# A change to a kernel

A Trainium2 kernel in raw Bass. Each change is traced through the code before it is run; then its result is given, and at the end why.

## The inputs

The reference program's inputs, by name, type and shape:

~~~text
x: float32 [6250, 16]
src: int32 [200000]
dst: int32 [200000]
edge_attr_16: float32 [200000, 16]
edge_weight: float32 [200000]
L2_gnn_W_msg: float32 [16, 256]
L2_gnn_b_msg: float32 [256]
L2_gnn_W_attn: float32 [16, 256]
L2_gnn_b_attn: float32 [256]
L3_gnn_W1: float32 [16, 32]
L3_gnn_b1: float32 [32]
L3_gnn_W2: float32 [32, 64]
L3_gnn_b2: float32 [64]
L3_gnn_W3: float32 [64, 128]
L3_gnn_b3: float32 [128]
L3_gnn_Wl1: float32 [128, 64]
L3_gnn_bl1: float32 [64]
L3_gnn_Wl2: float32 [64, 32]
L3_gnn_bl2: float32 [32]
L3_gnn_Wl3: float32 [32, 16]
L3_gnn_bl3: float32 [16]
~~~

## The kernel

This version passes the check below. Parts that the changes do not touch are left out, as marked.

~~~python
from contextlib import ExitStack
import concourse.bass as bass
from concourse import mybir
P = 128
# ... lines 5 to 10 stand in the diff
SLOTS = 8
EPS = 1e-5
BIG = 2e38
PAD_SCORE = -1e30
class SelfOrder:
    def __init__(self, eng, sem, base=0):
        self.eng, self.sem, self.n, self.i, self.per = eng, sem, base, None, 0
    def enter(self, i, per):
        self.i, self.per, self.start = i, per, self.n
# ... lines 20 to 27 left out
def hold(eng, sem, value):
    eng.wait_ge(sem, value)
    eng.nop(nofuse=True)
def bc(ap, axis, n):
    ap = ap.unsqueeze(axis)
    shape = list(ap.shape)
    shape[axis] = n
    return ap.broadcast_to(shape)
def gnn_program(nc, x, src, dst, edge_attr, edge_weight, W_msg, b_msg, W_attn, b_attn,
                W1, b1, W2, b2, W3, b3, Wl1, bl1, Wl2, bl2, Wl3, bl3, out):
    N, F = x.shape
    E = src.shape[0]
    A = -(-N // P)
    NP = A * P
# ... lines 42 to 44 left out
    U = 3
    TILES = -(-(OCTETS + NP) // P)
# ... lines 47 to 49 left out
    C = F * F
    AH = NP // 8
    EP = 125
# ... lines 53 to 58 stand in the diff
    ONES0 = len(ATTR_PARTS) * F
    PAD0 = ONES0 + 3
    KX = PAD0 + 1
    REC = 3 * C
    assert E % SLOTS == 0 and E % EP == 0 and EC % (2 * HG) == 0 and EC % (2 * CH) == 0 and F == 16 and C == 256
    dram = lambda name, shape, dt=F32: nc.dram_tensor(name, shape, dt).ap()
    info_d = dram("node_info", (NP, 4))
    h1_d, h2_d = dram("h1", (NP, F)), dram("h2", (NP, F))
    first_h_d = dram("first_edges_h", (E + NP, F))
# ... lines 68 to 73 stand in the diff
    by_part = lambda v: v.rearrange("(p c) -> p c", p=EP)
    nodes = lambda d: d.rearrange("(a b) f -> b a f", b=P)
    top = ExitStack()
    with top:
        n_names = [0]
        def alloc(ctx):
            def sb(name, shape, dt=F32):
                n_names[0] += 1
                return ctx.enter_context(nc.sbuf_tensor(f"{name}_{n_names[0]}", shape, dt))
            def ps(name, shape, dt=F32):
                n_names[0] += 1
                return ctx.enter_context(nc.psum_tensor(f"{name}_{n_names[0]}", shape, dt))
            return sb, ps
        def sem(name):
            return top.enter_context(nc.semaphore(name))
        sb, _ = alloc(top)
        iota = sb("iota", [P, AH])
        part = sb("part", [P, 1])
        ident = sb("ident", [P, P])
        ident_h = sb("ident_h", [P, P], BF16)
        before = sb("before", [P, P])
# ... lines 95 to 102 left out
        src_e = sb("src_e", [P, EC + 2 * CH], I32)
# ... lines 104 to 113 left out
        dinv = sb("dinv", [P, A])
        dinv_node = sb("dinv_node", [P, A])
# ... lines 116 to 122 stand in the diff
        n_landed = [0] * RING
        def mend_index(order, to, n_first, part, length, spare, some, alone):
# ... lines 125 to 131 left out
        def carry_over(order, last, whole, carry, width, n, bufs, sems, turn):
            tail, whole_t, carry_t, shifted, psT, psN, psC = bufs
# ... lines 134 to 144 left out
        def carry_over_pe(pe, last, whole, width, n, bufs, sems, turn):
            tail, whole_t, carry_t, shifted, psT, psN, psC = bufs
            s_end, s_endT, s_car, s_carT = sems
            pe.wait_ge(s_end, turn + 1)
            nc.tensor.transpose(psT[0:width, 0:n], last[0:n, :], ident[0:n, 0:n])
            nc.tensor.transpose(psN[0:width, 0:n], whole[0:n, 0:1].broadcast_to([n, width]),
                                ident[0:n, 0:n]).then_inc(s_endT, 1)
            pe.wait_ge(s_car, turn + 1)
            nc.tensor.transpose(psC[0:n, 0:width], shifted[:, 0:n], ident[0:width, 0:width]).then_inc(s_carT, 1)
        def edge_sums(name, width, table):
# ... lines 155 to 160 stand in the diff
                vals = sb("vals", [P, 2, ch, width])
                sums = sb("sums", [P, 2, ch, width])
                idx = sb("idx", [P, 2, CH], I32)
# ... lines 164 to 182 stand in the diff
                    if table is not None:
# ... lines 184 to 190 stand in the diff
                    for k in range(2):
                        pool.wait_ge(s_w[k], w0 + 16 * (nch // 2 + 1))
                    pool.wait_ge(s_blanked, turn * 16 + 16)
                    nc.gpsimd.indirect_dma_start(mended[0:EP, :], None, R,
                                                 bass.IndirectOffsetOnAxis(mend_e[0:EP, 0:1], 0)).then_inc(s_old, 16)
                    pool.wait_ge(s_new, turn + 1)
                    nc.gpsimd.indirect_dma_start(R, bass.IndirectOffsetOnAxis(mend_e[0:EP, 0:1], 0),
                                                 mended[0:EP, :], None).then_inc(s_mended, 16)
                    pool.wait_ge(s_mended, turn * 16 + 16)
                @block.sync
                def _(sp):
                    sp.wait_ge(s_blank, turn + 1)
# ... lines 203 to 208 stand in the diff
                                sp.dma_start(vals[0:EP, k, :, :],
# ... lines 210 to 217 stand in the diff
                    nc.vector.memset(blank[:, :], 0.0).then_inc(s_blank, 1)
                    order(nc.vector.memset(last[:, :], 0.0))
                    for k in range(2):
# ... lines 221 to 230 stand in the diff
                                for f8 in range(8):
                                    f = bass.ds(g * 8 + f8, 1)
# ... lines 233 to 237 left out
                            if table is not None:
                                nc.vector.tensor_copy(idx[0:EP, k, :],
                                                      src_e[0:EP, bass.ds(n * CH + 2 * CH, CH)]).then_inc(s_free, 1)
                            order(nc.vector.memset(tick[:, :], 0.0))
                            nc.vector.tensor_copy(last[0:EP, :], sums[0:EP, k, ch - 1, :]).then_inc(s_sum, 1)
                            hold(dve, s_sum, n + (sum0 + 1))
                        order.leave(nch // 2)
                    carry_over(order, last, whole_e, carry, width, EP, bufs, sems, turn)
                    dve.wait_ge(s_old, turn * 16 + 16)
                    nc.vector.tensor_tensor(mended[0:EP, :], mended[0:EP, :], carry[0:EP, :], ALU.add).then_inc(s_new, 1)
# ... lines 248 to 253 stand in the diff
            with ctx:
                sb, _ = alloc(ctx)
# ... lines 256 to 258 left out
                iters = A // RING
# ... lines 260 to 263 left out
                def _(pool):
                    with pool.Fori(0, iters) as i:
                        for j in range(RING):
                            hold(pool, idx_ready, i * RING + (base + j + 1))
                            nc.gpsimd.indirect_dma_start(
                                ring[:, j, :], None, table,
                                bass.IndirectOffsetOnAxis(idx[:, j:j + 1], 0)).then_inc(landed[j], 16)
# ... lines 271 to 291 left out
        ctx = ExitStack()
# ... lines 293 to 326 left out
            def _(pool):
                nc.gpsimd.iota(iota_i[:, :], [[1, AH]], 0, 0)
                nc.gpsimd.iota(part_i[:, :], [[0, 1]], 0, 1)
                nc.gpsimd.iota(nid_i[:, :], [[P, A]], 0, 1).then_inc(s_iota, 1)
# ... lines 331 to 404 left out
                hot_t = sb("hot_t", [P, 2, TILES])
                p_of = sb("p_of", [P, A])
                t_of = sb("t_of", [P, A])
                tab = sb("tab", [P, A, 4])
# ... lines 409 to 424 left out
                def _(pool):
                    nc.gpsimd.iota(p245_i[:, :], [[TILES, P + 1]], 0, 0).then_inc(s_i, 1)
# ... lines 427 to 500 left out
                def _(sp):
                    sp.wait_ge(s_tab, 1)
                    sp.dma_start(nodes(info_d), tab[:, :, :]).then_inc(s_tabw, 16)
                    sp.wait_ge(s_tabw, 16)
# ... lines 505 to 532 left out
                def _(pool):
                    nc.gpsimd.iota(rid_i[:, :], [[1, TILES]], 0, TILES).then_inc(s_r, 1)
                    run(pool)
# ... lines 536 to 567 left out
                def _(pool):
                    run(pool)
# ... lines 570 to 591 left out
        def normalise(order, act_sem, act_done, act_n, sbufs, table):
            mean, var, sq = sbufs
# ... lines 594 to 601 left out
            nc.vector.engine_nop().then_inc(act_sem, 1)
            dve.wait_ge(act_done, act_n)
            nc.vector.reciprocal(dinv[:, :], var[:, 1, :])
            order(nc.vector.reciprocal(mean[:, :], var[:, 0, :]))
# ... lines 606 to 641 stand in the diff
            (cnt,) = more
            order(nc.vector.tensor_scalar(cnt[:, :], deg[:, :], 1.0, None, ALU.max))
# ... lines 644 to 650 stand in the diff
            by_src = ps("by_src", [P, 2, 512])
            halves = ((0, 512), (512, AH - 512))
            GC = 8
# ... lines 654 to 657 left out
            with ctx:
# ... lines 659 to 669 left out
                def _(sp):
                    sp.wait_ge(s_zero, 1)
                    flat = first_h_d[0:E, :].rearrange("(p g c) f -> p g (c f)", p=EP, g=8)
                    for g in range(8):
                        sp.dma_start(flat[:, g, :], zeros[0:EP, :]).then_inc(s_clear, 16)
# ... lines 675 to 689 left out
                def _(dve):
# ... lines 691 to 702 left out
                    with dve.Fori(0, A // RING - 1) as i:
                        for j in range(RING):
# ... lines 705 to 707 left out
                            nc.vector.tensor_copy(rows[:, j:j + 1, :], table[:, a, :]).then_inc(s_put, 1)
                    steps["dve"] = order.n
            ctx = ExitStack()
            with ctx:
                sb, _ = alloc(ctx)
# ... lines 713 to 719 stand in the diff
                hd = sb("hd", [P, CH, F])
                num, den = sb("num", [P, CH, F]), sb("den", [P, CH, F])
# ... lines 722 to 727 left out
                s_lhs, s_hot, s_mm = sem("msgs_ready"), sem("hot_src_ready"), sem("scattered")
                s_z, s_wt = sem("zeros_ready"), sem("weight_in")
                s_hs, s_fh = [sem(f"src_h_in{k}") for k in range(2)], [sem(f"first_h_in{k}") for k in range(2)]
                s_free, s_fill = sem("src_h_used"), sem("dst_h_filled")
                block = ctx.enter_context(nc.Block())
                @block.gpsimd
                def _(pool):
                    with pool.Fori(0, NCH // 2) as i:
                        for k in range(2):
                            hold(pool, s_free, i * 2 + (k + 1))
                            for c in range(CH):
                                nc.gpsimd.indirect_dma_start(
                                    hs[0:EP, k, c, :], None, h1_d,
                                    bass.IndirectOffsetOnAxis(idx[0:EP, k, c:c + 1], 0)).then_inc(s_hs[k], 16)
                @block.sync
                def _(sp):
                    sp.dma_start(weight[0:EP, :], by_part(edge_weight)).then_inc(s_wt, 16)
                    rows = first_h_d[0:E, :].rearrange("(p c) f -> p c f", p=EP)
                    with sp.Fori(0, NCH // 2) as i:
                        for k in range(2):
                            n = i * 2 + k
                            hold(sp, s_fill, n + 1)
                            sp.dma_start(first_h[0:EP, k, :, :], rows[:, bass.ds(n * CH, CH), :]).then_inc(s_fh[k], 16)
# ... lines 751 to 810 left out
                def _(pe):
# ... lines 812 to 815 left out
                    with pe.Fori(0, NCH // 2) as i:
                        for kg in range(2 * GROUPS):
                            hold(pe, s_lhs, i * (2 * GROUPS) + (kg + 1))
                            for c in range(GC):
# ... lines 820 to 825 left out
                                last.then_inc(s_mm, 1)
                    for h, (h0, hn) in enumerate(halves):
                        nc.tensor.matmul(by_src[:, h, 0:hn], zero[:, 0:P], zero[:, 0:hn], start=False, stop=True,
                                         skip_group_check=True)
# ... lines 830 to 836 stand in the diff
                s_fl, s_tr, s_tc, s_w = sem("flat"), sem("turned"), sem("turned_copied"), sem("sums_written")
                block = ctx.enter_context(nc.Block())
                @block.vector
                def _(dve):
                    nc.vector.tensor_copy(flat[:, 0:512], by_src[:, 0, :])
                    nc.vector.tensor_copy(flat[:, 512:AH], by_src[:, 1, 0:AH - 512]).then_inc(s_fl, 1)
                    for c in range(7):
                        dve.wait_ge(s_tr, c + 1)
                        nc.vector.tensor_copy(turned[:, c, :], psT[c % 2][0:AC, 0:P]).then_inc(s_tc, 1)
                @block.tensor
                def _(pe):
                    pe.wait_ge(s_fl, 1)
                    for c in range(7):
                        if c >= 2:
                            pe.wait_ge(s_tc, c - 1)
                        nc.tensor.transpose(psT[c % 2][0:AC, 0:P], flat[:, c * AC:(c + 1) * AC], ident[:, :]).then_inc(s_tr, 1)
                @block.sync
                def _(sp):
                    sp.wait_ge(s_tc, 7)
                    sp.dma_start(s1_d.rearrange("(c q) w -> q c w", c=7), turned[:, :, :]).then_inc(s_w, 16)
                    sp.wait_ge(s_w, 16)
                    sp.dma_start(node_sums[:, :, :],
                                 s1_d.rearrange("h (l f) -> (h l) f", f=F).rearrange("(a b) f -> b a f", b=P)).then_inc(s_w, 16)
                    sp.wait_ge(s_w, 32)
        def add_layer1(order, more):
            u, v = more
            order(nc.vector.tensor_scalar(u[:, :, :], table[:, :, :], -0.2, 1.0, ALU.mult, ALU.add))
            order(nc.vector.tensor_tensor(u[:, :, :], u[:, :, :], table[:, :, :], ALU.mult))
            order(nc.vector.tensor_scalar(v[:, :, :], table[:, :, :], -1.0, None, ALU.add))
# ... lines 866 to 872 stand in the diff
            rec = [sb(f"rec{j}", [P, REC]) for j in range(U)]
            sums_of = lambda r: r[:, 0:2 * C]
            max_of = lambda r: r[:, 2 * C:REC]
            by_chan = lambda ap: ap.rearrange("p (i w o) -> p i w o", w=2, o=F)
            chan = lambda ap: ap.rearrange("p (i o) -> p i o", o=F)
# ... lines 878 to 934 left out
            with ctx:
                sb, ps = alloc(ctx)
# ... lines 937 to 942 left out
                idx = sb("idx", [P, U, SLOTS + 1], I32)
                hfix = sb("hfix", [P, SLOTS, F])
# ... lines 945 to 951 stand in the diff
                psW = ps("psW", [P, 6, 512])
                psT = ps("psT", [P, SLOTS, P], BF16)
                psS = ps("psS", [P, 512])
                s_w0, s_w = sem("wcat_parts_made"), sem("wcat_in")
                s_wi = sem("wcat_float_in")
                s_ext, s_extT, s_extC = sem("ext_made"), sem("ext_turned"), sem("ext_t_ready")
                s_mm, s_wf = sem("weights_made"), sem("weights_used")
                s_sub, s_exp, s_e1 = sem("shifted_scores"), sem("exps_made"), sem("terms_made")
                s_sum, s_rec = sem("terms_added"), sem("record_made")
                s_out = [sem(f"record_written{j}") for j in range(U)]
                s_blank = sem("spare_records_blank")
# ... lines 963 to 1047 left out
                def _(act):
# ... lines 1049 to 1053 left out
                    def turned(to):
# ... lines 1055 to 1059 left out
                    with act.Fori(0, ITERS // 2) as i:
                        for jj in range(2 * U):
                            j, k = jj % U, jj % 2
                            n = i * (2 * U) + jj
# ... lines 1064 to 1070 stand in the diff
                                nc.scalar.activation(sc, sc, ACT.Exp).then_inc(s_exp, 1)
                            hold(act, s_sum, n + 2)
                            nc.scalar.copy(sums_of(rec[(j + 2) % U]), psS[:, :]).then_inc(s_rec, 1)
                            build(i * 2, jj + AHEAD, (j + AHEAD) % U)
                    act.wait_ge(s_sum, TILES + 2)
                    nc.scalar.copy(sums_of(rec[(TILES - 1) % U]), psS[:, :]).then_inc(s_rec, 1)
                @block.vector
                def _(dve):
                    order = SelfOrder(dve, dve_step, steps["dve"])
# ... lines 1080 to 1085 stand in the diff
                    nc.vector.engine_nop().then_inc(s_extT, U)
                    nc.vector.engine_nop().then_inc(s_wf, 4)
                    nc.vector.engine_nop().then_inc(s_sum, 1)
                    nc.vector.engine_nop().then_inc(s_rec, 1)
# ... lines 1090 to 1095 left out
                    for whole, pieces in ((w_all, w_part), (b_all, b_part)):
                        for v in range(3):
                            order(nc.vector.tensor_copy(pieces[v][:, :, :, :], whole[:, :, :, :]))
# ... lines 1099 to 1108 stand in the diff
                            at = bass.ds(n, 1)
                            now, e = rec[j], e12[k]
# ... lines 1111 to 1116 left out
                            for q in range(4):
                                hold(dve, s_mm, n * 4 + (q + 1))
                                pair = psW[:, 2 * (q % 3):2 * (q % 3) + 2, :].rearrange("p b (i c) -> p (b i) c", i=F)
                                nc.vector.tensor_tensor(
# ... lines 1121 to 1132 stand in the diff
                                nc.vector.tensor_tensor(sc, sc, mb, ALU.subtract).then_inc(s_sub, 1)
                            for h in range(2):
# ... lines 1135 to 1145 stand in the diff
                sb, ps = alloc(ctx)
                HALF = C // P
                first = sb("first", [P, REC])
                ends = sb("ends", [P, 3, C])
# ... lines 1150 to 1160 left out
                s_e, s_et, s_x, s_xe, s_it, s_i, s_y, s_ye, s_rw, s_ro, s_old = (
# ... lines 1162 to 1166 left out
                def _(pool):
                    nc.gpsimd.indirect_dma_start(first[:, :], None, rec_d,
                                                 bass.IndirectOffsetOnAxis(mend_q[:, 0:1], 0)).then_inc(s_old, 16)
                    pool.wait_ge(s_rw, 1)
                    nc.gpsimd.indirect_dma_start(rec_d, bass.IndirectOffsetOnAxis(mend_q[:, 0:1], 0),
                                                 first[:, :], None).then_inc(s_ro, 16)
                    pool.wait_ge(s_ro, 16)
# ... lines 1174 to 1186 left out
                def _(act):
                    act.wait_ge(s_x, 1)
                    nc.scalar.activation(fade_t[:, :, :], fade_t[:, :, :], ACT.Exp)
                    nc.scalar.activation(part_t[:, :, :], part_t[:, :, :], ACT.Exp).then_inc(s_xe, 1)
                    act.wait_ge(s_y, 1)
                    nc.scalar.activation(f_a[:, :], f_a[:, :], ACT.Exp)
                    nc.scalar.activation(f_b[:, :], f_b[:, :], ACT.Exp).then_inc(s_ye, 1)
                @block.vector
                def _(dve):
# ... lines 1196 to 1226 left out
                    for n in range(3 * HALF):
                        ins = nc.vector.tensor_copy(into[:, n // HALF, (n % HALF) * P:(n % HALF + 1) * P], blk(psI, n))
# ... lines 1229 to 1242 left out
            def take_quotient(order, bufs, a, row):
                quot, total = bufs
                sums = by_chan(row[:, 0:2 * C])
# ... lines 1246 to 1251 left out
        def add_attn(order, more):
            order(nc.vector.tensor_tensor(xc[:, :, :], xc[:, :, :], node_sums[:, :, :], ALU.add))
# ... lines 1254 to 1261 stand in the diff
                ws = [sb(f"w{n}", list(w.shape)) for n, (w, _) in enumerate(layers)]
                bs = [sb(f"b{n}", [w.shape[1], 1]) for n, (w, _) in enumerate(layers)]
# ... lines 1264 to 1266 left out
                psA = ps("psA", [P, 2, 512])
                psB = ps("psB", [P, 2, 512])
# ... lines 1269 to 1278 stand in the diff
                        sp.dma_start(ws[n][:, :], w).then_inc(s_w, 16)
                        sp.dma_start(bs[n][:, :], b.rearrange("(f z) -> f z", z=1)).then_inc(s_w, 16)
                @block.vector
                def _(dve):
                    order = SelfOrder(dve, dve_step, steps["dve"])
                    with dve.Fori(0, iters) as i:
                        order.enter(i, 1)
# ... lines 1286 to 1325 stand in the diff
                        last.then_inc(s_bk, 1)
        lay3 = ExitStack()
        with lay3:
            sb, _ = alloc(lay3)
# ... lines 1330 to 1335 stand in the diff
                edge_totals(f"g{k}", width, sums[k])
# ... lines 1337 to 1343 stand in the diff
                        block = ctx.enter_context(nc.Block())
                        @block.sync
                        def _(sp):
                            sp.dma_start(nodes(z_d[k + 1]), z[k + 1][:, :, :]).then_inc(s_zw, 16)
                            sp.wait_ge(s_zw, 16)
# ... lines 1349 to 1355 stand in the diff
                block = ctx.enter_context(nc.Block())
                @block.sync
                def _(sp):
                    whole_a = N // P
                    sp.dma_start(out[0:whole_a * P, :].rearrange("(a b) f -> b a f", b=P),
                                 xc[:, 0:whole_a, :]).then_inc(s_out, 16)
                    sp.dma_start(out[whole_a * P:N, :], xc[0:N - whole_a * P, whole_a, :]).then_inc(s_out, 16)
                    sp.wait_ge(s_out, 32)
# ... lines 1364 to 1379 left out
~~~

## The check

Each version is built for the chip and then run in the instruction-level simulator with its race detector on. The run must end, and the outputs must be finite and agree with the reference within bounds. A version can fail by a data race, a semaphore race, a deadlock, NaN or inf, wrong values, a read of memory that it has not written, or a refusal by the build. The simulator fills memory that was never written with NaN and refuses most reads of bytes that still belong to an earlier tile.

## Change 1, to the kernel above

~~~diff
--- before.py
+++ after.py
@@ -5,6 +5,7 @@
 F32 = mybir.dt.float32
 I32 = mybir.dt.int32
 BF16 = mybir.dt.bfloat16
+FP16 = mybir.dt.float16
 ALU = mybir.AluOpType
 ACT = mybir.ActivationFunctionType
 AX = mybir.AxisListType
@@ -53,6 +54,9 @@
     EC = E // EP
     CH = 40
     NCH = EC // CH
+    AC = AH // 7
+    PE_COLS = {1: 16, 2: 10, 4: 5}
+    AH_COLS = EC + 2 * CH + (-(EC + 2 * CH)) % P
     RING = 7
     HG = 16
     ATTR_PARTS, W_PARTS = (0, 0, 0, 1, 1, 2), (0, 1, 2, 0, 1, 0)
@@ -68,6 +72,7 @@
     z_d = [dram(f"z{k}", (NP, f)) for k, f in enumerate((F, 2 * F, 4 * F))]
     R_d = {k: dram(f"edge_sums_{k}", (E + P, f)) for k, f in (("mean", F), ("g0", F), ("g1", 2 * F), ("g2", 4 * F))}
     rec_d = dram("softmax_rows", (ROWS + P, REC))
+    ah_d = dram("source_ah", (AH_COLS, EP), FP16)
     ext_d = dram("attr_parts", (OCTETS, SLOTS * KX), BF16)
     s1_d = dram("source_sums", (AH, P))
     src_oct = src.rearrange("(m s) -> m s", s=SLOTS)
@@ -116,7 +121,7 @@
         dve_step = sem("dve_step")
         act_step = sem("act_step")
         steps = {"dve": 0, "act": 0}
-        edge_sems = {}
+        edge_sems, pe_sems, pe_base = {}, [], [0] * 5
         idx_ready = sem("idx_ready")
         n_idx = [0]
         landed = [sem(f"landed{j}") for j in range(RING)]
@@ -155,6 +160,12 @@
             R = R_d[name]
             ch = CH if table is not None else 5 * CH
             nch = EC // ch
+            by_pe = 0 if table is None else PE_COLS[width // F]
+            by_dma = CH - by_pe
+            BC = 4 if by_pe % 4 == 0 else 5
+            BATCHES = by_pe // BC
+            TW = 8 * width
+            banks = -(-3 * TW // 512)
             ctx = ExitStack()
             with ctx:
                 sb, ps = alloc(ctx)
@@ -164,19 +175,40 @@
                 last = sb("last", [P, width])
                 carry, mended = sb("carry", [P, width]), sb("mended", [P, width])
                 blank, tick = sb("blank", [P, width]), sb("tick", [P, 1])
+                ends = ps("ends", [P, 512])
                 bufs = (sb("tail", [width, P]), sb("whole", [width, P]), sb("carry_t", [width, P]),
-                        sb("shifted", [width, P]), ps("psT", [P, 512]), ps("psN", [P, 512]), ps("psC", [P, 512]))
+                        sb("shifted", [width, P]), ends[:, 0:P], ends[:, P:2 * P], ends[:, 2 * P:3 * P])
                 if (table is None) not in edge_sems:
                     kind = "attr" if table is None else "conv"
-                    edge_sems[table is None] = [0] + [sem(f"{kind}_{n}") for n in (
+                    edge_sems[table is None] = [0, 0] + [sem(f"{kind}_{n}") for n in (
                         "values0", "values1", "values_used", "sums_made", "sums_written0", "sums_written1", "blank", "blanked",
                         "old_rows", "new_rows", "mended", "ends", "ends_turned", "carried", "carry_turned")]
-                (turn, s_val0, s_val1, s_free, s_sum, s_w0, s_w1, s_blank, s_blanked, s_old, s_new, s_mended,
+                (_, turn, s_val0, s_val1, s_free, s_sum, s_w0, s_w1, s_blank, s_blanked, s_old, s_new, s_mended,
                  *sems) = edge_sems[table is None]
-                edge_sems[table is None][0] += 1
+                edge_sems[table is None][1] += 1
                 s_val, s_w = (s_val0, s_val1), (s_w0, s_w1)
-                per = 16 * (CH if table is not None else 1)
-                val0, free0, sum0, w0 = (turn * n for n in (per * nch // 2, nch + 2, nch, 16 * (nch // 2 + 1)))
+                per = 16 * (by_dma if table is not None else 1)
+                if by_pe:
+                    tab_f = sums[0:AC, :, :, :].rearrange("p k c f -> p (k c f)")[:, 0:AH // AC * TW].rearrange(
+                        "p (c w) -> p c w", w=TW)
+                    tab = sb("tab", [AC, AH // AC, 3, TW], BF16)
+                    rowb = sb("rowb", [AC, 2, by_pe * EP], FP16)
+                    hot_t = [sb(f"hot_t{k}", [AC, AH // AC, BC * EP], BF16) for k in range(2)]
+                    mask = sb("mask", [P, by_pe, 8])
+                    masked = [sb(f"masked{k}", [P, 3, 8, width]) for k in range(2)]
+                    psG = [ps(f"psG{k}", [P, banks * 512]) for k in range(2)]
+                    if not pe_sems:
+                        pe_sems.extend(sem(f"conv_{n}") for n in (
+                            "table_in", "table_split", "rows_in0", "rows_in1", "rows_used", "hots_made", "picked",
+                            "picks_used"))
+                    s_tab, s_split, s_row0, s_row1, s_rowfree, s_hot, s_pick, s_pfree = pe_sems
+                    s_row = (s_row0, s_row1)
+                    (row0, rfree0, hot0, pick0, pfree0) = pe_base
+                    for n, more in enumerate((16 * (nch // 2 + 1), nch + (BATCHES == 1), nch * BATCHES + 1, nch * by_pe, nch * by_pe + 2)):
+                        pe_base[n] += more
+                free0, sum0, w0 = (turn * n for n in (nch + 2, nch, 16 * (nch // 2 + 1)))
+                val0 = edge_sems[table is None][0]
+                edge_sems[table is None][0] += per * nch // 2
                 block = ctx.enter_context(nc.Block())
                 @block.gpsimd
                 def _(pool):
@@ -184,7 +216,7 @@
                         with pool.Fori(0, nch // 2) as i:
                             for k in range(2):
                                 hold(pool, s_free, i * 2 + (free0 + k + 1))
-                                for c in range(ch):
+                                for c in range(by_dma):
                                     nc.gpsimd.indirect_dma_start(
                                         vals[0:EP, k, c, :], None, table,
                                         bass.IndirectOffsetOnAxis(idx[0:EP, k, c:c + 1], 0)).then_inc(s_val[k], 16)
@@ -203,6 +235,10 @@
                     sp.dma_start(R[E:E + P, :], blank[:, :]).then_inc(s_blanked, 16)
                     rows = R[0:E, :].rearrange("(p c) f -> p c f", p=EP)
                     attr = edge_attr.rearrange("(p c) f -> p c f", p=EP)
+                    if by_pe:
+                        sp.dma_start(tab_f[:, :, :], table.rearrange("(c p l) f -> p c (l f)", p=AC, l=8)).then_inc(s_tab, 16)
+                        for k in range(2):
+                            sp.dma_start(rowb[:, k, :], ah_rows(k * CH + by_dma, by_pe)).then_inc(s_row[k], 16)
                     with sp.Fori(0, nch // 2) as i:
                         if table is None:
                             for k in range(2):
@@ -210,8 +246,14 @@
                                              attr[:, bass.ds(i * (2 * ch) + k * ch, ch), :]).then_inc(s_val[k], 16)
                         for k in range(2):
                             n = i * 2 + k
+                            if by_pe:
+                                hold(sp, s_rowfree, n + (rfree0 + 1))
+                                sp.dma_start(rowb[:, k, :], ah_rows(n * CH + (2 * CH + by_dma), by_pe)).then_inc(s_row[k], 16)
                             hold(sp, s_sum, n + (sum0 + 1))
                             sp.dma_start(rows[:, bass.ds(n * ch, ch), :], sums[0:EP, k, :, :]).then_inc(s_w[k], 16)
+                    if by_pe:
+                        for k in range(2):
+                            sp.wait_ge(s_row[k], row0 + 16 * (nch // 2 + 1))
                 @block.vector
                 def _(dve):
                     order = SelfOrder(dve, dve_step, steps["dve"])
@@ -221,10 +263,50 @@
                         if table is not None:
                             nc.vector.tensor_copy(idx[0:EP, k, :], src_e[0:EP, k * CH:(k + 1) * CH]).then_inc(s_free, 1)
                         nc.vector.engine_nop().then_inc(s_w[k], 16)
+                    if by_pe:
+                        nc.vector.engine_nop().then_inc(s_pfree, 2)
+                        dve.wait_ge(s_tab, turn * 16 + 16)
+                        for v in range(3):
+                            order(nc.vector.tensor_copy(tab[:, :, v, :], tab_f[:, :, :]))
+                            order(nc.vector.tensor_tensor(tab_f[:, :, :], tab_f[:, :, :], tab[:, :, v, :], ALU.subtract))
+                        nc.vector.engine_nop().then_inc(s_split, 1)
+                    def make_hots(to, k, b):
+                        for c in range(AH // AC):
+                            ins = nc.vector.tensor_scalar(hot_t[to][:, c, :], rowb[:, k, b * BC * EP:(b + 1) * BC * EP],
+                                                           ah_id[0:AC, c:c + 1], None, ALU.is_equal)
+                        ins.then_inc(s_hot, 1)
+                    if by_pe:
+                        dve.wait_ge(s_row[0], row0 + 16)
+                        make_hots(0, 0, 0)
+                        if BATCHES == 1:
+                            nc.vector.engine_nop().then_inc(s_rowfree, 1)
                     with dve.Fori(0, nch // 2) as i:
-                        order.enter(i, 2)
+                        order.enter(i, 2 * (2 + by_pe if by_pe else 1))
                         for k in range(2):
                             n = i * 2 + k
+                            if by_pe:
+                                order(nc.vector.tensor_tensor(mask[0:EP, :, :], bc(bl_e[0:EP, bass.ds(n * CH + by_dma, by_pe)], 2, 8),
+                                                              bc(iota[0:EP, 0:8], 1, by_pe), ALU.is_equal))
+                            for b in range(BATCHES):
+                                nb, nk = (b + 1) % BATCHES, k if b + 1 < BATCHES else 1 - k
+                                if nk != k:
+                                    hold(dve, s_row[nk], (i + k) * 16 + (row0 + 16))
+                                make_hots((k * BATCHES + b + 1) % 2, nk, nb)
+                                if nb == BATCHES - 1:
+                                    nc.vector.engine_nop().then_inc(s_rowfree, 1)
+                                for c in range(BC):
+                                    col = b * BC + c
+                                    x = col % 2 if by_pe % 2 == 0 else (k * by_pe + col) % 2
+                                    hold(dve, s_pick, n * by_pe + (pick0 + col + 1))
+                                    m = bc(bc(mask[0:EP, col, :], 1, 3), 3, width)
+                                    order(nc.vector.tensor_tensor(
+                                        masked[x][0:EP, :, :, :],
+                                        psG[x][0:EP, 0:3 * TW].rearrange("p (v l f) -> p v l f", v=3, l=8), m, ALU.mult))
+                                    nc.vector.tensor_reduce(vals[0:EP, k, by_dma + col, :],
+                                                            masked[x][0:EP, :, :, :].rearrange("p v l f -> p f (v l)"),
+                                                            AX.X, ALU.add).then_inc(s_pfree, 1)
+                            if by_pe:
+                                hold(dve, s_pfree, n * by_pe + (pfree0 + 2 + by_pe))
                             hold(dve, s_val[k], i * per + (val0 + per))
                             hold(dve, s_w[k], i * 16 + (w0 + 16))
                             with dve.Fori(0, width // 8) as g:
@@ -248,6 +330,23 @@
                     steps["dve"] = order.n
                 @block.tensor
                 def _(pe):
+                    if by_pe:
+                        pe.wait_ge(s_split, turn + 1)
+                        with pe.Fori(0, nch // 2) as i:
+                            for kb in range(2 * BATCHES):
+                                hold(pe, s_hot, i * (2 * BATCHES) + (hot0 + kb + 1))
+                                for c in range(BC):
+                                    col = kb * BC + c
+                                    x = col % 2
+                                    hold(pe, s_pfree, i * (2 * by_pe) + (pfree0 + col + 1))
+                                    for bank in range(banks):
+                                        f0, f1 = bank * 512, min(3 * TW, bank * 512 + 512)
+                                        for a in range(AH // AC):
+                                            ins = nc.tensor.matmul(
+                                                psG[x][0:EP, f0:f1], hot_t[kb % 2][:, a, c * EP:(c + 1) * EP],
+                                                tab[:, a, :, :].rearrange("p v w -> p (v w)")[:, f0:f1],
+                                                start=(a == 0), stop=(a == AH // AC - 1))
+                                    ins.then_inc(s_pick, 1)
                     carry_over_pe(pe, last, whole_e, width, EP, bufs, sems, turn)
         def gather_nodes(table, index, width, take, n_order=0, scratch=None):
             ctx = ExitStack()
@@ -606,36 +705,42 @@
             order(nc.vector.tensor_tensor(mean[:, :], mean[:, :], is_node[:, :], ALU.mult))
             order(nc.vector.tensor_tensor(table[:, :, :], table[:, :, :], bc(mean[:, :], 2, F), ALU.mult))
             order(nc.vector.tensor_scalar(table[:, :, :], table[:, :, :], 0.0, None, ALU.max))
-        def node_stage(name, before_norm, sb_extra, table, table_d, after_norm=None):
+        stage_sems = []
+        def node_stage(before_norm, sb_extra, table, table_d, after_norm=None):
             ctx = ExitStack()
             with ctx:
                 sb, _ = alloc(ctx)
                 mean, var, sq = sb("mean", [P, A]), sb("var", [P, 2, A]), sb("sq", [P, A, F])
                 more = sb_extra(sb)
-                s_var, s_std, s_tab, s_w = (sem(f"{name}_var"), sem(f"{name}_std"), sem(f"{name}_table"),
-                                            sem(f"{name}_written"))
+                if not stage_sems:
+                    stage_sems.extend([0] + [sem(f"norm_{n}") for n in ("var", "std", "table", "written")])
+                turn, s_var, s_std, s_tab, s_w = stage_sems
+                stage_sems[0] += 1
                 block = ctx.enter_context(nc.Block())
                 @block.vector
                 def _(dve):
                     order = SelfOrder(dve, dve_step, steps["dve"])
                     before_norm(order, more)
-                    normalise(order, s_var, s_std, 1, (mean, var, sq), table)
+                    normalise(order, s_var, s_std, turn + 1, (mean, var, sq), table)
                     if after_norm:
                         after_norm(order, more)
                     nc.vector.engine_nop().then_inc(s_tab, 1)
                     steps["dve"] = order.n
                 @block.scalar
                 def _(act):
-                    act.wait_ge(s_var, 1)
+                    act.wait_ge(s_var, turn + 1)
                     nc.scalar.activation(var[:, :, :], var[:, :, :], ACT.Sqrt).then_inc(s_std, 1)
                 @block.sync
                 def _(sp):
-                    sp.wait_ge(s_tab, 1)
+                    sp.wait_ge(s_tab, turn + 1)
                     sp.dma_start(nodes(table_d), table[:, :, :]).then_inc(s_w, 16)
-                    sp.wait_ge(s_w, 16)
+                    sp.wait_ge(s_w, turn * 16 + 16)
         sb, _ = alloc(top)
         node_sums = sb("node_sums", [P, A, F])
         table = sb("table", [P, A, F])
+        def ah_rows(c0, n):
+            cols = bass.ds(c0, n) if not isinstance(c0, int) else slice(c0, c0 + n)
+            return ah_d[cols, :].rearrange("c p -> (c p)").unsqueeze(0).broadcast_to([AC, n * EP])
         edge_sums("mean", F, None)
         edge_totals("mean", F, node_sums)
         def add_mean(order, more):
@@ -644,7 +749,7 @@
             order(nc.vector.reciprocal(cnt[:, :], cnt[:, :]))
             order(nc.vector.tensor_tensor(node_sums[:, :, :], node_sums[:, :, :], bc(cnt[:, :], 2, F), ALU.mult))
             order(nc.vector.tensor_tensor(xc[:, :, :], xc[:, :, :], node_sums[:, :, :], ALU.add))
-        node_stage("norm1", add_mean, lambda sb: (sb("cnt", [P, A]),), table, h1_d)
+        node_stage(add_mean, lambda sb: (sb("cnt", [P, A]),), table, h1_d)
         lay1 = ExitStack()
         with lay1:
             sb, ps = alloc(lay1)
@@ -713,7 +818,7 @@
                 BF = lambda name, shape: sb(name, shape, BF16)
                 ah_i = sb("ah_i", [P, EC], I32)
                 ah, bl = sb("ah", [P, EC]), sb("bl", [P, EC])
-                iota_h = sb("iota_h", [P, AH], mybir.dt.float16)
+                iota_h = sb("iota_h", [P, AH], FP16)
                 weight = sb("weight", [P, EC])
                 idx = sb("idx", [P, 2, CH], I32)
                 hs, first_h = sb("hs", [P, 2, CH, F]), sb("first_h", [P, 2, CH, F])
@@ -830,7 +935,6 @@
             ctx = ExitStack()
             with ctx:
                 sb, ps = alloc(ctx)
-                AC = AH // 7
                 flat = sb("flat", [P, AH])
                 turned = sb("turned", [AC, 7, P])
                 psT = [ps(f"psT{k}", [P, 512]) for k in range(2)]
@@ -866,7 +970,7 @@
             order(nc.vector.tensor_tensor(u[:, :, :], u[:, :, :], v[:, :, :], ALU.mult))
             order(nc.vector.scalar_tensor_tensor(u[:, :, :], u[:, :, :], 0.1, node_sums[:, :, :], ALU.add, ALU.add))
             order(nc.vector.tensor_tensor(xc[:, :, :], xc[:, :, :], u[:, :, :], ALU.add))
-        node_stage("norm2", add_layer1, lambda sb: (sb("u", [P, A, F]), sb("v", [P, A, F])), table, h2_d)
+        node_stage(add_layer1, lambda sb: (sb("u", [P, A, F]), sb("v", [P, A, F])), table, h2_d)
         lay2 = ExitStack()
         with lay2:
             sb, _ = alloc(lay2)
@@ -945,7 +1049,8 @@
                 ext = sb("ext", [P, U, SLOTS, KX], BF16)
                 ext_t = sb("ext_t", [P, U, SLOTS, P], BF16)
                 e12 = [sb(f"e12{k}", [P, SLOTS, F, 2, F]) for k in range(2)]
-                m_oct, m_prev, fade = sb("m_oct", [P, C]), sb("m_prev", [P, C]), sb("fade", [P, C])
+                m_oct, m_prev = sb("m_oct", [P, C]), sb("m_prev", [P, C])
+                fade = [sb(f"fade{k}", [P, C]) for k in range(2)]
                 faded = sb("faded", [P, 2 * C])
                 reset = sb("reset", [P, TILES])
                 blank = sb("blank", [P, REC])
@@ -1064,7 +1169,7 @@
                             hold(act, s_extT, n + (U + 2))
                             turned((j + 1) % U)
                             hold(act, s_sub, n * 3 + 1)
-                            nc.scalar.activation(fade[:, :], fade[:, :], ACT.Exp).then_inc(s_exp, 1)
+                            nc.scalar.activation(fade[k][:, :], fade[k][:, :], ACT.Exp).then_inc(s_exp, 1)
                             for h in range(2):
                                 hold(act, s_sub, n * 3 + (h + 2))
                                 sc = e12[k][:, 4 * h:4 * h + 4, :, 0, :].rearrange("p s i o -> p (s i) o")
@@ -1080,6 +1185,9 @@
                     def next_idx(j, src_col, octet_col):
                         nc.vector.tensor_copy(idx[:, j:j + 1, 0:SLOTS], src_col)
                         nc.vector.tensor_copy(idx[:, j, SLOTS:SLOTS + 1], octet_col).then_inc(idx_ready, 1)
+                    def fade_sums(j, k):
+                        nc.vector.tensor_tensor(by_chan(faded[:, :]), by_chan(sums_of(rec[j])),
+                                                bc(chan(fade[k][:, :]), 2, 2), ALU.mult).then_inc(s_e1, 1)
                     for j in range(U):
                         next_idx(j, src_q[:, j:j + 1, :], octet[:, j:j + 1])
                         nc.vector.engine_nop().then_inc(s_out[j], 16)
@@ -1099,10 +1207,12 @@
                             order(nc.vector.tensor_tensor(whole[:, :, :, :], whole[:, :, :, :], pieces[v][:, :, :, :], ALU.subtract))
                     nc.vector.engine_nop().then_inc(s_w0, 1)
                     nc.vector.memset(max_of(rec[U - 1]), -BIG / 2)
-                    nc.vector.memset(faded[:, :], 0.0).then_inc(s_e1, 3)
+                    nc.vector.memset(sums_of(rec[1]), 0.0)
+                    nc.vector.memset(fade[1][:, :], 0.0)
+                    nc.vector.memset(faded[:, :], 0.0).then_inc(s_e1, 2)
                     order(nc.vector.tensor_scalar(reset[:, :], starts[:, :], -BIG, None, ALU.mult))
                     with dve.Fori(0, ITERS // 2) as i:
-                        order.enter(i, 4 * 2 * U)
+                        order.enter(i, 3 * 2 * U)
                         for jj in range(2 * U):
                             j, k = jj % U, jj % 2
                             n = i * (2 * U) + jj
@@ -1121,12 +1231,14 @@
                                     e[:, 2 * q:2 * q + 2, :, :, :].rearrange("p s i w o -> p (s i) (w o)"), pair,
                                     bc(hfix[:, 2 * q:2 * q + 2, :].rearrange("p s i -> p (s i)"), 2, 2 * F),
                                     ALU.mult).then_inc(s_wf, 1)
+                            hold(dve, s_rec, n + 1)
+                            fade_sums((j + 1) % U, 1 - k)
                             hold(dve, s_wf, n * 4 + 8)
                             order(nc.vector.tensor_reduce(chan(m_oct[:, :]), e[:, :, :, 0, :].rearrange("p s i o -> p i o s"),
                                                           AX.X, ALU.max))
                             hold(dve, s_out[j], i * 32 + (16 + 16 * (jj // U)))
                             order(nc.vector.tensor_tensor(max_of(now), m_prev[:, :], m_oct[:, :], ALU.max))
-                            nc.vector.tensor_tensor(fade[:, :], m_prev[:, :], max_of(now), ALU.subtract).then_inc(s_sub, 1)
+                            nc.vector.tensor_tensor(fade[k][:, :], m_prev[:, :], max_of(now), ALU.subtract).then_inc(s_sub, 1)
                             mb = bc(chan(max_of(now)), 1, 4)
                             for h in range(2):
                                 sc = e[:, 4 * h:4 * h + 4, :, 0, :]
@@ -1135,11 +1247,9 @@
                                 hold(dve, s_exp, n * 3 + (h + 2))
                                 ex, e1 = (e[:, 4 * h:4 * h + 4, :, w, :].rearrange("p s i o -> p (s i) o") for w in range(2))
                                 nc.vector.tensor_tensor(e1, e1, ex, ALU.mult).then_inc(s_e1, 1)
-                            hold(dve, s_rec, n + 2)
-                            nc.vector.tensor_tensor(by_chan(faded[:, :]), by_chan(sums_of(rec[(j + 2) % U])),
-                                                    bc(chan(fade[:, :]), 2, 2), ALU.mult).then_inc(s_e1, 1)
-                            order(nc.vector.tensor_copy(m_oct[:, 0:1], fade[:, 0:1]))
                         order.leave(ITERS // 2)
+                    dve.wait_ge(s_rec, TILES + 1)
+                    fade_sums((TILES - 2) % U, (TILES - 1) % 2)
                     steps["dve"] = order.n
             ctx = ExitStack()
             with ctx:
@@ -1254,8 +1364,9 @@
         def scale_z(order, more):
             order(nc.vector.tensor_tensor(dinv_node[:, :], dinv[:, :], is_node[:, :], ALU.mult))
             order(nc.vector.tensor_tensor(table[:, :, :], table[:, :, :], bc(dinv[:, :], 2, F), ALU.mult))
-        node_stage("norm3", add_attn, lambda sb: (), table, z_d[0], scale_z)
-        def dense(name, f0, z_in, sums, layers, emit, width):
+        node_stage(add_attn, lambda sb: (), table, z_d[0], scale_z)
+        dense_sems, dense_base = [], [0] * 4
+        def dense(f0, z_in, sums, layers, emit, width):
             ctx = ExitStack()
             with ctx:
                 sb, ps = alloc(ctx)
@@ -1269,10 +1380,15 @@
                 psC = ps("psC", [P, 512])
                 halves = ((0, 0, 512), (1, 512, RING * P - 512))
                 L = len(layers)
-                s_w, s_st, s_tr, s_ac, s_mm, s_bk = (sem(f"{name}_{n}") for n in (
-                    "weights", "staged", "turned", "activated", "multiplied", "turned_back"))
+                iters = A // RING
+                if not dense_sems:
+                    dense_sems.extend(sem(f"dense_{n}") for n in (
+                        "weights", "staged", "turned", "activated", "multiplied", "turned_back"))
+                s_w, s_st, s_tr, s_ac, s_mm, s_bk = dense_sems
+                w0, st0, ac0, mm0 = dense_base
+                for n, more in enumerate((32 * L, iters, iters * (L + 1), iters * L)):
+                    dense_base[n] += more
                 block = ctx.enter_context(nc.Block())
-                iters = A // RING
                 @block.sync
                 def _(sp):
                     for n, (w, b) in enumerate(layers):
@@ -1286,40 +1402,40 @@
                         a = bass.ds(i * RING, RING)
                         order(nc.vector.tensor_tensor(stage[:, :, :], sums[:, a, :], z_in[:, a, :], ALU.add))
                         nc.vector.tensor_tensor(stage[:, :, :], stage[:, :, :], bc(dinv[:, a], 2, f0), ALU.mult).then_inc(s_st, 1)
-                        hold(dve, s_bk, i + 1)
+                        hold(dve, s_bk, i + (st0 + 1))
                         emit(a, psC[:, 0:RING * width].rearrange("p (a f) -> p a f", f=width))
                         order.leave(iters)
                     order(nc.vector.engine_nop())
                     steps["dve"] = order.n
                 @block.scalar
                 def _(act):
-                    act.wait_ge(s_w, 32 * L)
+                    act.wait_ge(s_w, w0 + 32 * L)
                     with act.Fori(0, iters) as i:
-                        hold(act, s_tr, i + 1)
+                        hold(act, s_tr, i + (st0 + 1))
                         for h, c0, cn in halves:
                             last = nc.scalar.copy(acts[0][:, c0:c0 + cn], psA[0:f0, h, 0:cn])
                         last.then_inc(s_ac, 1)
                         for n in range(L):
-                            hold(act, s_mm, i * L + (n + 1))
+                            hold(act, s_mm, i * L + (mm0 + n + 1))
                             for h, c0, cn in halves:
                                 last = nc.scalar.activation(acts[n + 1][:, c0:c0 + cn], psB[0:dims[n + 1], h, 0:cn],
                                                             ACT.Relu, bias=bs[n][:, 0:1])
                             last.then_inc(s_ac, 1)
                 @block.tensor
                 def _(pe):
-                    pe.wait_ge(s_w, 32 * L)
+                    pe.wait_ge(s_w, w0 + 32 * L)
                     with pe.Fori(0, iters) as i:
-                        hold(pe, s_st, i + 1)
+                        hold(pe, s_st, i + (st0 + 1))
                         for a in range(RING):
                             last = nc.tensor.transpose(psA[0:f0, a // 4, (a % 4) * P:(a % 4 + 1) * P], stage[:, a, :], ident[:, :])
                         last.then_inc(s_tr, 1)
                         for n in range(L):
-                            hold(pe, s_ac, i * (L + 1) + (n + 1))
+                            hold(pe, s_ac, i * (L + 1) + (ac0 + n + 1))
                             for h, c0, cn in halves:
                                 last = nc.tensor.matmul(psB[0:dims[n + 1], h, 0:cn], ws[n][:, :], acts[n][:, c0:c0 + cn],
                                                         start=True, stop=True)
                             last.then_inc(s_mm, 1)
-                        hold(pe, s_ac, i * (L + 1) + (L + 1))
+                        hold(pe, s_ac, i * (L + 1) + (ac0 + L + 1))
                         for a in range(RING):
                             last = nc.tensor.transpose(psC[:, a * width:(a + 1) * width], acts[L][:, a * P:(a + 1) * P],
                                                        ident[0:width, 0:width])
@@ -1330,6 +1446,41 @@
             z = [table, sb("z1", [P, A, 2 * F]), sb("z2", [P, A, 4 * F])]
             sums = [node_sums, sb("sums1", [P, A, 2 * F]), sb("sums2", [P, A, 4 * F])]
             convs = ((W1, b1), (W2, b2), (W3, b3))
+            bl_e = sb("bl_e", [P, EC])
+            ah_id = sb("ah_id", [P, AH // AC])
+            ctx = ExitStack()
+            with ctx:
+                sb, ps = alloc(ctx)
+                ah_i, ah = sb("ah_i", [P, EC], I32), sb("ah", [P, AH_COLS])
+                turned = sb("turned", [P, AH_COLS // P, EP], FP16)
+                psA = [ps(f"psA{k}", [P, 512]) for k in range(2)]
+                s_ah, s_t, s_c, s_w = (sem(f"ah_{n}") for n in ("made", "turned", "copied", "written"))
+                block = ctx.enter_context(nc.Block())
+                @block.vector
+                def _(dve):
+                    order = SelfOrder(dve, dve_step, steps["dve"])
+                    order(nc.vector.memset(ah[:, EC:AH_COLS], 0.0))
+                    order(nc.vector.tensor_scalar(ah_i[:, :], src_e[:, 0:EC], 3, None, ALU.logical_shift_right))
+                    order(nc.vector.tensor_copy(ah[:, 0:EC], ah_i[:, :]))
+                    nc.vector.engine_nop().then_inc(s_ah, 1)
+                    nc.vector.scalar_tensor_tensor(bl_e[:, :], ah[:, 0:EC], -8.0, src_e[:, 0:EC], ALU.mult, ALU.add)
+                    order(nc.vector.tensor_scalar(ah_id[:, :], iota[:, 0:AH // AC], float(AC), part[:, 0:1], ALU.mult, ALU.add))
+                    for n in range(AH_COLS // P):
+                        dve.wait_ge(s_t, n + 1)
+                        nc.vector.tensor_copy(turned[:, n, :], psA[n % 2][:, 0:EP]).then_inc(s_c, 1)
+                    steps["dve"] = order.n
+                @block.tensor
+                def _(pe):
+                    pe.wait_ge(s_ah, 1)
+                    for n in range(AH_COLS // P):
+                        if n >= 2:
+                            pe.wait_ge(s_c, n - 1)
+                        nc.tensor.transpose(psA[n % 2][:, 0:EP], ah[0:EP, n * P:(n + 1) * P], ident[0:EP, 0:EP]).then_inc(s_t, 1)
+                @block.sync
+                def _(sp):
+                    sp.wait_ge(s_c, AH_COLS // P)
+                    sp.dma_start(ah_d.rearrange("(n q) p -> q n p", q=P), turned[:, :, :]).then_inc(s_w, 16)
+                    sp.wait_ge(s_w, 16)
             for k in range(3):
                 width = F << k
                 edge_sums(f"g{k}", width, z_d[k])
@@ -1337,7 +1488,7 @@
                 if k < 2:
                     def emit(a, ps, k=k):
                         nc.vector.tensor_tensor(z[k + 1][:, a, :], ps, bc(dinv_node[:, a], 2, 2 * F << k), ALU.mult)
-                    dense(f"conv{k}", width, z[k], sums[k], [convs[k]], emit, 2 * width)
+                    dense(width, z[k], sums[k], [convs[k]], emit, 2 * width)
                     s_zw = sem(f"z{k + 1}_written")
                     ctx = ExitStack()
                     with ctx:
@@ -1349,7 +1500,7 @@
                 else:
                     def emit(a, ps):
                         nc.vector.tensor_tensor(xc[:, a, :], xc[:, a, :], ps, ALU.add)
-                    dense("mlp", width, z[k], sums[k], [convs[k], (Wl1, bl1), (Wl2, bl2), (Wl3, bl3)], emit, F)
+                    dense(width, z[k], sums[k], [convs[k], (Wl1, bl1), (Wl2, bl2), (Wl3, bl3)], emit, F)
             s_out = sem("out_written")
             ctx = ExitStack()
             with ctx:
~~~

### Trace

1. Hunks in order.
- FP16 name; AC = AH//7, PE_COLS, AH_COLS, DRAM `ah_d`.
- `pe_sems`, `pe_base`.
- `edge_sums`: one PSUM bank `ends` replaces three; new `tab`, `rowb`, `hot_t`, `mask`, `masked`, `psG`; `val0` becomes a running base; Pool gathers `by_dma` columns; SP loads table and rows; DVE builds one-hots and reduces picks; PE runs the picks.
- `node_stage` and `dense` share semaphores with bases.
- Softmax loop: `fade` doubled, `fade_sums` moved into the next trip, `s_e1` preset 3 to 2, order count 4 to 3.
- New block makes `bl_e`, `ah_id`, `ah_d`.

2. Shapes. A is a multiple of 7 and AH lies above 512 and at most 896. With A=49: NP=6272, AH=784, AC=112, AH//AC=7. Taking EC=1600 (consistent with TILES near 245), nch=40 and AH_COLS = 1680+112 = 1792 = 14·128. The last row load is n=39: columns up to 1560+120 = 1680, inside 1792. In bounds.

3. PSUM. Width 64: TW=512, banks=3, so two psG take 6 banks plus `ends` gives 7 of 8. Width 32: 768 floats, 2 banks each. Width 16: 384, one each. Each matmul writes [f0:f1] of at most 512 fp32, one bank. Do the three views in `ends` collide? psT and psN are written before `s_endT`, and psC only after `s_car`. The DVE reads between them stand in left-out lines, but the shifted ends depend on psT/psN data. Nothing printed breaks it.

4. SBUF at width 64: vals and sums 40,960 bytes, tab 21,504, hot_t 17,500, masked 12,288, rowb 2,500, small ones about 4 KB, so near 99 KB; lay3 adds about 44 KB. The top-level total cannot be formed, but the printed tensors leave wide room.

5. Staging in `sums`: the view needs 7·8·width = 56·width floats per partition, and 80·width exist. `"(c p l) f -> p c (l f)"` gives row c·112+p, and `ah_id` = iota·112+part is the same id. Ids reach 783, exact in fp16. The bf16 split is ordered at each step. PE waits `s_split >= turn + 1`. The final sums overwrite the stage on the same DVE after those ordered reads.

6. One-hot buffers. Does `make_hots` overwrite a buffer PE still reads? Batch m+1 goes to buffer (m+1)%2, last used by batch m-1; DVE held `s_pick` for every column of m-1 before reaching batch m. `s_pick` sits on the last matmul of a column, and the Trainium skill's TensorE page says MATMULs complete in program order. Safe, including the wrap, since 2·BATCHES is even.

7. Rows. By_pe 16, 10, 5 give BATCHES 4, 2, 1. k=0: the hold asks for row0+16(i+1) on slot 1, the initial load for i=0. k=1: row0+16(i+2) on slot 0, which SP issued at k=0 of the same i. Last trip: 16·21 = base increment 16·(20+1). `s_rowfree`: nch increments, plus one when BATCHES is 1; SP waits n+rfree0+1, which means chunk n is fully consumed. Could SP, behind `s_sum` of n-1, block DVE? DVE in chunk n needs chunk n+1's rows, issued at SP step n-1 before that step's `s_sum` hold. No cycle. SP drains both slots at the end. One load is in flight per semaphore, as the DMA page asks.

8. Picks. `s_pfree` starts 2 above base; PE column 2 waits base+3, DVE's reduce of column 0, which follows the multiply that read psG[0]. Parity: by_pe=5, k=1, col=0 gives x=1 on both sides (PE kb·BC+c = 5). Bases: 40·by_pe for picks, +2 for frees, nch·BATCHES+1 for hots; all match. The final hold `n * by_pe + (pfree0 + 2 + by_pe)` covers every reduce before `vals` is read. PE and DVE use different psG banks at any time.

9. DVE legality. The multiply has one PSUM input; the mask view has three free dims with steps 0,1,0, of the kind of `bc(chan(...), 2, 2)`. Orders per chunk: mask 1, by_pe multiplies, tick 1, so 2+by_pe, as entered; with no table, 1. The reduce view merges v and l (8·width and width steps). masked[x] is rewritten after an intervening ordered multiply.

10. `s_val`: per = 16·by_dma, 20 trips per slot, and the base grows by per·nch//2. Correct for 24, 30, 35 gathers.

11. Zero times non-finite in padding rows? A one-hot now multiplies every z row. z1 uses `dinv_node`, zero in padding; the first table is masked by `is_node`. Degree preparation is left out; printed lines show nothing non-finite.

12. The `ah` block. Pad columns are memset, the shift and copy ordered, then `s_ah`. Transposes alternate banks with `s_c >= n-1`. DMA waits 14 copies. `src_e[:, 0:EC]` reads 128 partitions; whether rows 125 to 127 were set stands in left-out lines.

13. Shared stage semaphores: waits turn+1 and 16·turn+16. `dense`: bases 32L, iters, iters(L+1), iters·L equal the increments printed.

14. Softmax. Trip n now makes fade(n-1)·record(n-2): rec[(j+1)%3], fade[1-k], hold `s_rec >= n+1`. Act increments `s_rec` to n+1 in trip n-1 while writing rec slot n-2. n=0 uses rec[1] and fade[1], both memset and followed by an order. The last, after the loop, waits TILES+1. `s_e1` reaches 3n+3, 3n+4, 3n+5 as before. The exp of fade(n-1) was seen through `s_exp` in trip n-1.

15. Removing the tail hold `s_rec >= n+2` also removes a guard: does trip n+2 write e12[k] before PE has read terms n? Its multiplies precede its own `s_rec` hold, so that hold does not guard them; `s_mm` for weights n+2 coming after sum n on PE would. Likewise faded(n-1) now follows weights n, so PE must issue weights n before waiting 3n+3. A PE order of weights n, then sum n-1 closes both. The PE lines are left out; that order is neither shown nor contradicted. fade[k] itself is rewritten two trips later, after ordered operations.

16. Weighing. Every printed count closes. The riskiest new access is the e12 rewrite, closed by `hold(dve, s_mm, n * 4 + (q + 1))` together with PE's order; next are src_e's last partitions. No printed line shows a failure, so the forecast is a pass, with a race or deadlock in the softmax loop as the remaining risk.

Verdict before the run: it passes the check (chance of passing: 72 in 100).

### Result

The version passed the check.

## Why change 1 passed

A near version failed with a data race:

~~~text
RaceCondition: Single-core race (core 0)
WRITE(masked_231) without proper synchronization with prior op READ(masked_231) which is DVE instruction #9784, but this WRITE is only synchronized with DVE instructions through #9783.
Prior Instruction I-6839 : DVE TensorReduce wait:S[dve_step]>=R[DVE_tmp_6836] out=[dt.float32@vals_213_set+384:[[1280, 125], [1, 16]]] in=[dt.float32@masked_231_set:[[384, 125], [1, 16], [16, 24]]] op=AluOpType.add axis=AxisListType.X  update:S[conv_picks_used]++1
[cut]
~~~

From that version to this one:

~~~diff
--- before.py
+++ after.py
@@ -196,5 +196,5 @@
                     hot_t = [sb(f"hot_t{k}", [AC, AH // AC, BC * EP], BF16) for k in range(2)]
                     mask = sb("mask", [P, by_pe, 8])
-                    masked = sb("masked", [P, 3, 8, width])
+                    masked = [sb(f"masked{k}", [P, 3, 8, width]) for k in range(2)]
                     psG = [ps(f"psG{k}", [P, banks * 512]) for k in range(2)]
                     if not pe_sems:
@@ -301,8 +301,8 @@
                                     m = bc(bc(mask[0:EP, col, :], 1, 3), 3, width)
                                     order(nc.vector.tensor_tensor(
-                                        masked[0:EP, :, :, :],
+                                        masked[x][0:EP, :, :, :],
                                         psG[x][0:EP, 0:3 * TW].rearrange("p (v l f) -> p v l f", v=3, l=8), m, ALU.mult))
                                     nc.vector.tensor_reduce(vals[0:EP, k, by_dma + col, :],
-                                                            masked[0:EP, :, :, :].rearrange("p v l f -> p f (v l)"),
+                                                            masked[x][0:EP, :, :, :].rearrange("p v l f -> p f (v l)"),
                                                             AX.X, ALU.add).then_inc(s_pfree, 1)
                             if by_pe:
~~~

The easiest place to break is reuse of `masked`. `order` waits for the multiply, but the reduce that reads its result only increments `s_pfree`, and DVE does not wait for that before the next multiply.

The near version had one buffer. Its message names a reduce writing `vals` at +384. With width 16 that is column 24, so k=0, col 0. The unprinted write is likely the multiply of col 1: it was ordered through #9783, likely col 0's multiply, while the read is #9784. The col 1 hold on `s_pick` does not help, since PE's wait there, `pfree0 + 2`, is met by the preset.

With `masked[x]`, col's multiply reuses the buffer read by col-2's reduce. That reduce precedes col-1's multiply, whose completion `order` awaits. A second chain also covers it: PE waits `pfree0 + col + 1` before pick col, and DVE holds on that pick. For `by_pe` 5, `(k * by_pe + col) % 2` keeps the alternation across chunks: col 4 of k=0 takes 0 and col 0 of k=1 takes 1.

The rule comes from the message. The Trainium skill's VectorE page likewise says the DRAIN does not make a same-engine read-after-write safe.

On a chip. No chip run of this version is shown, and a pass in the simulator leaves that open.

The trace in hindsight. The forecast was right. Step 9 decided the near version's point in one sentence, "masked[x] is rewritten after an intervening ordered multiply", and step 8's `base+3` for column 2 supplies the second chain, though step 16 ranked the e12 rewrite as riskier. Recounted and right: `(i + k) * 16`, 16·21, 40·by_pe, 2+by_pe, `s_e1` at 3n+3 to 3n+5, 1792 columns, 7 PSUM banks. EC=1600 and A=49 in step 2 are assumed. Steps 3, 11, 12 and 15 rested partly on left-out lines; the pass settles for the checker the psT/psN/psC sharing, the padding rows, `src_e` on the last partitions, and PE's order in the softmax loop.

To carry over. When a loop on one engine writes a scratch tile and then reads it with an instruction that signals only another engine's semaphore, check which instruction the next write's wait covers. With two buffers, check also that the parity keeps alternating across the loop boundary when the count is odd.
